# Normalised tokens through grouped attention and a routed mixture of experts

A Trainium2 kernel in raw Bass, and a series of changes to it. Each change is traced through the code, then its result is given.

The kernel normalises 1024 tokens, adds a shared expert and the top 4 of 16 routed experts for each token, and adds causal attention with 32 query heads in 8 groups. Five engine blocks run in parallel and are ordered only by semaphores that the code counts by hand. Routed tokens are laid out in 47 slots of 128 rows: GpSimd copies the slot's row numbers into `gidx`, an indirect DMA brings those rows of `xn_rows` into one of the two halves of `xg`, and TensorE transposes and multiplies them. `Steps` keeps a Python count of an engine's own increments: `did` attaches an increment of 1 to an instruction, and `wait` awaits `base + n`. Matmul results pass through the eight PSUM banks, which ScalarE and VectorE evacuate.

## The inputs

The reference program's inputs, by name, type and shape:

~~~text
L0_attn_x: float32 [4, 256, 512]
L0_attn_Wq: float32 [512, 512]
L0_attn_Wkv: float32 [512, 256]
L0_attn_Wo: float32 [512, 512]
L0_attn_bo: float32 [512]
L0_ffn_gate_w: float32 [16, 512]
L0_ffn_bias: float32 [16]
L0_ffn_Wg: float32 [16, 256, 512]
L0_ffn_Wu: float32 [16, 256, 512]
L0_ffn_Wd: float32 [16, 512, 256]
L0_ffn_Sg: float32 [256, 512]
L0_ffn_Su: float32 [256, 512]
L0_ffn_Sd: float32 [512, 256]
~~~

## The kernel

This version passes the check below. Parts that the changes do not touch are left out, as marked.

~~~python
from contextlib import ExitStack
import concourse.bass as bass
from concourse import mybir
F32 = mybir.dt.float32
F32R = mybir.dt.float32r
BF16 = mybir.dt.bfloat16
F16 = mybir.dt.float16
I32 = mybir.dt.int32
ALU = mybir.AluOpType
ACT = mybir.ActivationFunctionType
AX = mybir.AxisListType
P = 128
B, T, D = 4, 256, 512
NTOK = B * T
NT = NTOK // P
KD = D // P
H, G = 32, 8
HD = D // H
REP = H // G
QT = T // P
NE, TOPK, FI = 16, 4, 256
FK = FI // P
NSLOT = (TOPK * NTOK + (NE - TOPK) + NE * (P - 1)) // P
NBUF = 3
WCOLS = KD * 2 * FI + FK * D
GUC = KD * 2 * FI
VG = G * HD + NE
QROWS = 3 * HD
VCOL = 3 * HD + 1
QF = H * HD // P
SCALE = HD ** -0.5
BIG = 1.0e30
EPS = 1e-5
class Steps:
    def __init__(self, eng, sem):
        self.eng, self.sem, self.base, self.n = eng, sem, 0, 0
    def did(self, instruction):
        instruction.then_inc(self.sem, 1)
        self.n += 1
    def wait(self):
        self.eng.wait_ge(self.sem, self.base + self.n)
def block_program(nc, x, wqk, wvg, wo, bo, ebias, wexp, out):
    table = nc.dram_tensor("slot_table", [P, NSLOT * 2], F32, kind="Internal").ap()
    xn_rows = nc.dram_tensor("xn_rows", [NTOK, D], F32, kind="Internal").ap()
    q_parts = nc.dram_tensor("q_parts", [QF, P, 2, T], F32, kind="Internal").ap()
    k_parts = nc.dram_tensor("k_parts", [P, 2, NTOK], F32, kind="Internal").ap()
    y_rows = nc.dram_tensor("y_rows", [NSLOT * P, D], F32, kind="Internal").ap()
    ctx = ExitStack()
    with ctx:
        def sb(name, shape, dt):
            return ctx.enter_context(nc.sbuf_tensor(name, shape, dt))
        def sem(name):
            return ctx.enter_context(nc.semaphore(name))
        acc = sb("acc", [P, NT, D], F32)
        xn = sb("xn", [P, NT, D], F32)
        xT = sb("xT", [P, KD, NTOK], F32)
        wbuf = sb("wbuf", [P, NBUF, WCOLS], F32)
        wqk_sb = sb("wqk_sb", [P, KD, (H + G) * HD], F32)
        wvg_sb = sb("wvg_sb", [P, KD, VG], F32)
        wo_sb = sb("wo_sb", [P, KD, D], F32)
        bo_sb = sb("bo_sb", [P, D], F32)
        ebias_sb = sb("ebias_sb", [P, NE], F32)
        stage = sb("stage", [P, 2, QF, T], F32R)
        q_pack = sb("q_pack", [P, H // 2, T], F32R)
        k_pack = sb("k_pack", [P, B, T], F32R)
        v_pack = sb("v_pack", [P, NT, G, VCOL + 1], BF16)
        ident = sb("ident", [P, P], F32)
        ident_b = sb("ident_b", [P, P], BF16)
        mask_b = sb("mask_b", [P, P], BF16)
        before_b = sb("before_b", [P, P], BF16)
        ones_b = sb("ones_b", [P, P], BF16)
        ones_f = sb("ones_f", [P, NT * NE], F32)
        kcount = sb("kcount", [P, TOPK], F32)
        tile4 = sb("tile4", [P, NT], F32)
        lim = sb("lim", [P, NT - 1], F32)
        siota = sb("siota", [P, NSLOT], F32)
        zeros = sb("zeros", [P, NSLOT * 2], F32)
        gidx = sb("gidx", [P, 2], I32)
        gnone = sb("gnone", [P, 2], F32)
        xg = sb("xg", [P, 2, D], F32)
        xgT = sb("xgT", [P, 2, KD, P], F32)
        th = sb("th", [P, 2, FI], F32)
        zh = sb("zh", [P, FI], F32)
        zz = sb("zz", [P, 2, FI], F32)
        zT = sb("zT", [P, 2, FK, P], F32)
        ysb = sb("ysb", [P, 2, D], F32)
        pexp = wbuf[:, 0, 0:3072].rearrange("p (b n) -> p b n", b=2)
        phi = wbuf[:, 1, 0:1536].bitcast(F16).rearrange("p (b n) -> p b n", b=2)
        plo = wbuf[:, 2, 0:1536].bitcast(F16).rearrange("p (b n) -> p b n", b=2)
        negm = sb("negm", [P, 2 * QT, H], F32)
        negmT = sb("negmT", [QT * H, P], F32R)
        den = sb("den", [P, QT * REP], F32)
        csum = sb("csum", [P, QT * REP, HD], F32)
        ctxs = sb("ctxs", [P, QT, D], F32)
        ctxT = sb("ctxT", [P, QT, KD, P], F32)
        osb = ysb
        stats = sb("stats", [P, NT, 6], F32)
        mv = sb("mv", [P, NT, 2], F32)
        sm = sb("sm", [P, 7, NT], F32)
        vg_sb = sb("vg_sb", [P, NT, VG], F32)
        vres = sb("vres", [P, 2, NT, G * HD], F32)
        rt = sb("rt", [P, 14, NT, NE], F32)
        top8 = sb("top8", [P, NT, 8], F32)
        need = sb("need", [P, 6, NT], F32)
        mask16 = sb("mask16", [P, NT, NE], BF16)
        oh = sb("oh", [P, 4, NT, TOPK, NE], F32)
        ecount = sb("ecount", [P, 6, NE], F32)
        sgt = sb("sgt", [P, NE, NT - 1], F32)
        scmp = oh[:, 2:4].rearrange("p c t k e -> p (c t k e)")[:, 0:NSLOT * NE].rearrange("p (s e) -> p s e", e=NE)
        sexp = sb("sexp", [P, 2, NSLOT], F32)
        sexp_i = sb("sexp_i", [P, 5, NSLOT], I32)
        end_i = sb("end_i", [P, NE], I32)
        dest_f = sb("dest_f", [P, NT, TOPK], F32)
        dest_i = sb("dest_i", [P, NT, TOPK], I32)
        tpos_i = sb("tpos_i", [P, 4, NT, TOPK], I32)
        pair = sb("pair", [P, NT, TOPK, 2], F32)
        tab = sb("tab", [P, NSLOT, 2], F32)
        psum = ctx.enter_context(nc.psum_tensor("psum", [P, 8, 512], F32))
        def bank(i, cols=512):
            return psum[:, i, 0:cols]
        (const_ready, credit, sqrt_in, sqrt_done, dve_step, dve2, pool_step, xn_ready, xnT_ps, xnT_sb, xn_stored,
         vg_ps, vg_done, rexp_done, mask_ready, ranks_ps, slots_known, pair_ready, table_zero, scattered,
         table_back, bo_added, v_ready) = [sem(n) for n in (
            "const_ready credit sqrt_in sqrt_done dve_step dve2 pool_step xn_ready xnT_ps xnT_sb xn_stored "
            "vg_ps vg_done rexp_done mask_ready ranks_ps slots_known pair_ready table_zero scattered "
            "table_back bo_added v_ready").split()]
        (xt_ps, xt_sb, gu_ps, th_done, z_done, zt_ps, zt_sb, dn_ps, y_sb) = [sem(n) for n in (
# ... lines 128 to 142 left out
        def arrivals(e):
            return e // NBUF + 1 + (e % NBUF == NBUF - 1)
        PACKS = 18 * 16
        U0 = NT
        NU = NT + NSLOT
        block = ctx.enter_context(nc.Block())
        @block.sync
        def _(sp):
# ... lines 151 to 153 left out
            sp.dma_start(wvg_sb[:, :, :], wvg).then_inc(wvg_in, 16)
            sp.dma_start(ebias_sb[:, :], ebias.rearrange("(a n) -> a n", a=1).broadcast_to([P, NE])).then_inc(small_in, 16)
            sp.dma_start(bo_sb[:, :], bo.rearrange("(a n) -> a n", a=1).broadcast_to([P, D])).then_inc(small_in, 16)
            sp.dma_start(wbuf[:, NBUF - 1, :], wexp[NE]).then_inc(we_in[NBUF - 1], 16)
            sp.dma_start(wqk_sb[:, :, :], wqk).then_inc(wqk_in, 16)
            for t in range(NT):
                sp.wait_ge(xn_ready, t + 1)
                sp.dma_start(xn_rows[t * P:(t + 1) * P, :], xn[:, t, :]).then_inc(xn_stored, 16)
            for e in range(NBUF - 1):
                sp.dma_start(wbuf[:, e, :], wexp[e]).then_inc(we_in[e], 16)
# ... lines 164 to 167 left out
            for e in range(NBUF - 1, NE):
# ... lines 169 to 172 left out
                else:
                    last = sp.value_load(end_i[0:1, e - NBUF:e - NBUF + 1], min_val=1, max_val=NSLOT)
                    sp.wait_ge(dn_ps, last + U0)
                sp.dma_start(wbuf[:, e % NBUF, :], wexp[e]).then_inc(we_in[e % NBUF], 16)
            for e in (NE - 2, NE - 1):
# ... lines 178 to 184 left out
            with sp.Fori(0, B) as b:
                sp.wait_ge(st_ps, G * b + 1)
                for row, part in enumerate((0, 1, 0)):
                    for half in range(2):
                        base = 64 * half + HD * row
                        sp.dma_start(k_pack[base:base + HD, :, :].rearrange("r c t -> r (c t)").bitcast(F32),
                                     k_parts[bass.ds(2 * HD * b + half * HD, HD), part, :]).then_inc(packed, 16)
                for f in range(QF):
                    sp.wait_ge(lo_done, QF * b + (B + f + 3))
                    sp.dma_start(q_parts[f], stage[:, :, f, :].bitcast(F32)).then_inc(parts_out[f], 16)
                for f in range(QF):
                    sp.wait_ge(parts_out[f], 16 * b + 16)
                    for row, part in enumerate((0, 0, 1)):
                        base = 64 * (f // 2) + HD * row
                        sp.dma_start(q_pack[base:base + HD, 8 * (f % 2):8 * (f % 2) + 8, :].bitcast(F32),
                                     q_parts[f, :, part, :].rearrange("(h r) t -> r h t", r=HD)).then_inc(packed, 16)
                sp.wait_ge(nmT_sb, b + 1)
# ... lines 202 to 208 left out
            for qt in range(QT):
                sp.wait_ge(out_dma[qt], 16 * B + 1)
        @block.gpsimd
        def _(pool):
            own = Steps(pool, pool_step)
            pool.sem_inc(exp_done, 1)
            own.did(nc.gpsimd.memset(ident[:, :], 0.0))
            own.did(nc.gpsimd.memset(ident_b[:, :], 0.0))
            own.did(nc.gpsimd.memset(mask_b[:, :], 0.0))
            own.did(nc.gpsimd.memset(before_b[:, :], 1.0))
            own.did(nc.gpsimd.memset(zeros[:, :], 0.0))
            own.did(nc.gpsimd.memset(ones_b[:, :], 1.0))
            own.did(nc.gpsimd.memset(ones_f[:, :], 1.0))
            own.did(nc.gpsimd.memset(v_pack[:, :, :, :], 1.0))
            own.wait()
            for m in (ident, ident_b):
                own.did(nc.gpsimd.affine_select(out=m[:, :], in_=m[:, :], compare_op=ALU.not_equal, fill=1.0, base=0,
                                                pattern=[[-1, P]], channel_multiplier=1))
            own.did(nc.gpsimd.affine_select(out=mask_b[:, :], in_=mask_b[:, :], compare_op=ALU.is_ge, fill=-BIG, base=0,
                                            pattern=[[-1, P]], channel_multiplier=1))
            own.did(nc.gpsimd.affine_select(out=before_b[:, :], in_=before_b[:, :], compare_op=ALU.is_gt, fill=0.0, base=0,
                                            pattern=[[1, P]], channel_multiplier=-1))
            for m, step, base in ((kcount, 1, 1), (tile4, TOPK, 0), (lim, P, P), (siota, 1, 0)):
                own.did(nc.gpsimd.iota(m[:, :], pattern=[[step, m.shape[1]]], base=base, channel_multiplier=0,
                                       allow_small_or_imprecise_dtypes=True))
            for k in range(TOPK):
                own.did(nc.gpsimd.iota(pair[:, :, k, 0].bitcast(I32), pattern=[[P, NT]], base=0, channel_multiplier=1))
            own.wait()
            pool.dma_start(table, zeros[:, :]).then_inc(table_zero, 16)
            pool.sem_inc(const_ready, 1)
            pool.wait_ge(xn_ready, NT)
            pool.wait_ge(small_in, 32)
            nc.gpsimd.tensor_tensor(acc[:, :, :], acc[:, :, :],
                                    bo_sb[:, :].rearrange("p (a d) -> p a d", a=1).broadcast_to([P, NT, D]),
                                    ALU.add).then_inc(bo_added, 1)
            pool.wait_ge(table_zero, 16)
            pool.wait_ge(pair_ready, 1)
            for j in range(NT):
                for k in range(TOPK):
                    nc.gpsimd.indirect_dma_start(
                        out=table.rearrange("p (s c) -> (p s) c", c=2),
                        out_offset=bass.IndirectOffsetOnAxis(ap=tpos_i[:, 3, j, k:k + 1], axis=0),
                        in_=pair[:, j, k, :], in_offset=None).then_inc(scattered, 16)
            pool.wait_ge(table_back, 16)
            pool.wait_ge(xn_stored, 16 * NT)
            def gather(s, par, free):
                if free is not None:
                    pool.wait_ge(xt_ps, free)
                own.did(nc.gpsimd.tensor_copy(gidx[:, par:par + 1], tab[:, bass.ds(s, 1), 0].bitcast(I32)))
                own.wait()
                own.did(nc.gpsimd.tensor_tensor(gnone[:, par:par + 1], ones_f[:, 0:1], ones_f[:, 0:1], ALU.mult))
                nc.gpsimd.indirect_dma_start(
                    out=xg[:, par, :], out_offset=None, in_=xn_rows,
                    in_offset=bass.IndirectOffsetOnAxis(ap=gidx[:, par:par + 1], axis=0)).then_inc(xg_in[par], 16)
            gather(0, 0, None)
            gather(1, 1, None)
            n0 = own.n
            with pool.Fori(0, (NSLOT - 3) // 2) as i:
                own.base, own.n = n0 + 4 * i, 0
                gather(2 * i + 2, 0, 2 * i + 1)
                gather(2 * i + 3, 1, 2 * i + 2)
            own.base, own.n = 0, n0 + 2 * (NSLOT - 3)
            gather(NSLOT - 1, 0, NSLOT - 2)
            pool.wait_ge(y_out[0], 16 * ((NSLOT + 1) // 2))
            pool.wait_ge(y_out[1], 16 * (NSLOT // 2))
            pool.wait_ge(sh_sb, NT)
            for b in range(B):
                for g in range(G):
                    i = G * b + g
                    j, k = i // TOPK, i % TOPK
                    if k:
                        pool.wait_ge(comb[k - 1], 16 * (j + 1))
                    nc.gpsimd.indirect_dma_start(
                        out=acc[:, j, :], out_offset=None, in_=y_rows,
                        in_offset=bass.IndirectOffsetOnAxis(ap=dest_i[:, j, k:k + 1], axis=0),
                        compute_op=ALU.add).then_inc(comb[k], 16)
                    pool.wait_ge(exp_done, i + 2)
                    par = g % 2
                    first = pexp[:, par, 0:1024].rearrange("p (r q) -> p r q", r=REP)[:, :, 0:P]
                    second = pexp[:, par, 1024:1536].rearrange("p (r q) -> p r q", r=REP)
                    for m, block_ in enumerate((first, second)):
                        nc.gpsimd.affine_select(out=block_, in_=block_, compare_op=ALU.is_ge, fill=0.0, base=0,
                                                pattern=[[0, REP], [1, P]], channel_multiplier=-1).then_inc(masked, 1)
        @block.scalar
        def _(act):
            act.sem_inc(y_sb, 2)
            act.wait_ge(sqrt_in, 1)
            nc.scalar.activation(sm[:, 1, :], sm[:, 0, :], ACT.Sqrt).then_inc(sqrt_done, 1)
            for t in range(NT):
                act.wait_ge(xnT_ps, t + 1)
                nc.scalar.activation(xT[:, :, t * P:(t + 1) * P],
                                     bank(t % 2).rearrange("p (k n) -> p k n", k=KD), ACT.Copy).then_inc(xnT_sb, 1)
            for t in range(NT):
                act.wait_ge(vg_ps, t + 1)
                nc.scalar.activation(vg_sb[:, t, :], bank(2 + t % 2, VG), ACT.Copy).then_inc(vg_done, 1)
            act.wait_ge(vg_done, NT)
            nc.scalar.activation(rt[:, 0, :, :], vg_sb[:, :, G * HD:VG], ACT.Exp, scale=-1.0).then_inc(rexp_done, 1)
            def tanh(n, par):
                act.wait_ge(gu_ps, n + 1)
                act.wait_ge(z_done, n - 1)
                nc.scalar.activation(th[:, par, :], bank(4 + par, FI), ACT.Tanh, scale=0.5).then_inc(th_done, 1)
            def zt_evac(n, par):
                act.wait_ge(zt_ps, n + 1)
                nc.scalar.activation(zT[:, par, :, :], bank(3, FI).rearrange("p (k n) -> p k n", k=FK),
                                     ACT.Copy).then_inc(zt_sb, 1)
            def y_evac(n, s, par, count):
                act.wait_ge(dn_ps, n + 1)
                if count is not None:
                    act.wait_ge(y_out[par], count)
                nc.scalar.activation(ysb[:, par, :], bank(6 + par), ACT.Copy,
                                     scale=tab[:, bass.ds(s, 1), 1]).then_inc(y_sb, 1)
                act.wait_ge(y_sb, s + 3)
                act.dma_start(y_rows[bass.ds(s * P, P), :], ysb[:, par, :]).then_inc(y_out[par], 16)
            for n in range(NT):
                act.wait_ge(gu_ps, n + 1)
                if n >= 2:
                    act.wait_ge(z_done, n - 1)
                nc.scalar.activation(th[:, n % 2, :], bank(4 + n % 2, FI), ACT.Tanh, scale=0.5).then_inc(th_done, 1)
                if n:
                    zt_evac(n - 1, (n - 1) % 2)
# ... lines 329 to 331 left out
            for n in (U0 + 1, U0 + 2):
                tanh(n, n % 2)
                zt_evac(n - 1, (n - 1) % 2)
                y_evac(n - 1, n - 1 - U0, (n - 1) % 2, None)
            with act.Fori(0, (NSLOT - 3) // 2) as i:
                for q in range(2):
                    n = 2 * i + (U0 + 3 + q)
# ... lines 339 to 341 left out
            zt_evac(NU - 1, 0)
            y_evac(NU - 1, NSLOT - 1, 0, 16 * ((NSLOT - 1) // 2))
            for c in range(B):
                act.wait_ge(qk_ps, c + 1)
                nc.scalar.activation(stage[:, 0, c, :], bank(c % 2, T), ACT.Copy).then_inc(hi_done, 1)
            act.wait_ge(k_out, 16 * B)
            with act.Fori(0, B) as b:
                for f in range(QF):
                    act.wait_ge(qk_ps, QF * b + (B + f + 1))
                    if f == 0:
                        act.wait_ge(packed, PACKS * b + 1)
                    nc.scalar.activation(stage[:, 0, f, :], bank(f % 2, T), ACT.Copy).then_inc(hi_done, 1)
                act.wait_ge(nmT_ps, b + 1)
                nc.scalar.activation(negmT[:, :], psum[0:QT * H, 5, 0:P], ACT.Copy).then_inc(nmT_sb, 1)
                def high(g):
                    act.wait_ge(masked, 2 * (G * b + g + 1))
                    act.wait_ge(pv_ps, G * b + g + 1)
                    nc.scalar.activation(phi[:, g % 2, :], pexp[:, g % 2, :], ACT.Copy).then_inc(hi16_done, 1)
# ... lines 360 to 372 left out
        def _(dve):
            own = Steps(dve, dve_step)
            V = nc.vector
# ... lines 376 to 401 left out
            for t in range(NT):
                V.tensor_scalar(xn[:, t, :], acc[:, t, :], mv[:, t, 0:1], sm[:, 6, t:t + 1], ALU.subtract,
                                ALU.mult).then_inc(xn_ready, 1)
            def op(ins):
                own.did(ins)
                own.wait()
            def over_experts(a):
                return a.rearrange("p (t a) -> p t a", a=1).broadcast_to([P, NT, NE])
# ... lines 410 to 432 left out
            op(V.tensor_tensor(chosen, rt[:, 8, :, :], above, ALU.add))
            V.tensor_copy(mask16[:, :, :], chosen).then_inc(mask_ready, 1)
            own.did(V.tensor_tensor_scan(flat(rt[:, 10, :, :]), ones_f[:, :], flat(chosen), 0.0, ALU.mult, ALU.add))
            op(V.tensor_tensor(rt[:, 11, :, :], chosen, score, ALU.mult))
# ... lines 437 to 441 left out
            def per_choice(a):
                return a.rearrange("p t (a e) -> p t a e", a=1).broadcast_to([P, NT, TOPK, NE])
# ... lines 444 to 448 left out
            op(V.tensor_reduce(pair[:, :, :, 1], oh[:, 2], AX.X, ALU.add))
            dve.wait_ge(ranks_ps, 2)
            op(V.tensor_copy(ecount[:, 0, :], bank(1, NE)))
            by_limit = [P, NE, NT - 1]
# ... lines 453 to 481 left out
            def gated(n, par):
                dve.wait_ge(th_done, n + 1)
                if not isinstance(n, int) or n:
                    dve.wait_ge(z_done, n)
                own.did(V.scalar_tensor_tensor(out=zh[:, :], in0=th[:, par, :], scalar=1.0, in1=bank(4 + par, FI),
                                               op0=ALU.add, op1=ALU.mult))
                own.wait()
                V.scalar_tensor_tensor(out=zz[:, par, :], in0=zh[:, :], scalar=0.5, in1=psum[:, 4 + par, FI:2 * FI],
                                       op0=ALU.mult, op1=ALU.mult).then_inc(z_done, 1)
            def xt_evac(s, par):
                dve.wait_ge(xt_ps, s + 1)
                V.tensor_copy(xgT[:, par, :, :], bank(2).rearrange("p (k n) -> p k n", k=KD)).then_inc(xt_sb, 1)
            def shared_out(n):
                dve.wait_ge(dn_ps, n + 1)
                dve.wait_ge(bo_added, 1)
                V.tensor_tensor(acc[:, n, :], acc[:, n, :], bank(6 + n % 2), ALU.add).then_inc(sh_sb, 1)
            def zz_free(n):
                if not isinstance(n, int) or n >= 2:
                    dve.wait_ge(zt_ps, n - 1)
# ... lines 501 to 547 left out
            def low_part(n, f):
                dve.wait_ge(hi_done, n + 1)
                V.tensor_tensor(stage[:, 1, f, :], bank(f % 2, T), stage[:, 0, f, :].bitcast(F32),
                                ALU.subtract).then_inc(lo_done, 1)
# ... lines 552 to 554 left out
            with dve.Fori(0, B) as b:
# ... lines 556 to 558 left out
                for g in range(G):
                    for qt in range(QT):
# ... lines 561 to 563 left out
                        V.tensor_reduce(negm[:, qt, REP * g:REP * g + REP], s_, AX.X, ALU.max,
                                        negate=True).then_inc(negm_done, 1)
                def context(g):
                    dve.wait_ge(pv_ps, G * b + g + 3)
                    sums = bank(5, QT * REP * VCOL).rearrange("p (c n) -> p c n", c=QT * REP)
                    own.did(V.reciprocal(den[:, :], sums[:, :, VCOL - 1]))
                    V.tensor_reduce(csum[:, :, :], sums[:, :, 0:3 * HD].rearrange("p c (j d) -> p c d j", j=3), AX.X,
# ... lines 571 to 573 left out
                    V.tensor_tensor(ctxs[:, :, g * REP * HD:(g + 1) * REP * HD].rearrange("p a (r d) -> p a r d", r=REP),
                                    csum[:, :, :].rearrange("p (a r) d -> p a r d", a=QT),
                                    den[:, :].rearrange("p (a r c) -> p a r c", a=QT, c=1).broadcast_to([P, QT, REP, HD]),
                                    ALU.mult).then_inc(ctx_done, 1)
                    dve.wait_ge(ctx_done, G * b + g + 1)
                for g in range(G):
# ... lines 580 to 585 left out
                for qt in range(QT):
# ... lines 587 to 589 left out
                    V.tensor_tensor(osb[:, qt, :], acc[:, bass.ds(QT * b + qt, 1), :].rearrange("p a d -> p (a d)"),
                                    bank(qt), ALU.add).then_inc(out_sb, 1)
        @block.tensor
        def _(pe):
            MM, TR = nc.tensor.matmul, nc.tensor.transpose
# ... lines 595 to 598 left out
            for t in range(NT):
                pe.wait_ge(xn_ready, t + 1)
                if t >= 2:
                    pe.wait_ge(xnT_sb, t - 1)
                for k in range(KD):
                    last = TR(psum[:, t % 2, k * P:(k + 1) * P], xn[:, t, k * P:(k + 1) * P], ident[:, :])
                last.then_inc(xnT_ps, 1)
            pe.wait_ge(wvg_in, 16)
            for t in range(NT):
                pe.wait_ge(xnT_sb, t + 1)
                if t >= 2:
                    pe.wait_ge(vg_done, t - 1)
                for k in range(KD):
                    last = MM(bank(2 + t % 2, VG), xT[:, k, t * P:(t + 1) * P], wvg_sb[:, k, :], start=k == 0,
                              stop=k == KD - 1)
                last.then_inc(vg_ps, 1)
            def gate_up(n, par, lhs, weights):
                if not isinstance(n, int) or n >= 2:
                    pe.wait_ge(z_done, n - 1)
                for k in range(KD):
                    last = MM(bank(4 + par), lhs(k), weights(k * 2 * FI), start=k == 0, stop=k == KD - 1)
                last.then_inc(gu_ps, 1)
            def z_transpose(n, par):
                pe.wait_ge(z_done, n + 1)
                if not isinstance(n, int) or n >= 1:
                    pe.wait_ge(zt_sb, n)
                for k in range(FK):
                    last = TR(psum[:, 3, k * P:(k + 1) * P], zz[:, par, k * P:(k + 1) * P], ident[:, :])
                last.then_inc(zt_ps, 1)
            def down(n, par, weights):
                pe.wait_ge(zt_sb, n + 1)
                if not isinstance(n, int) or n >= U0:
                    pe.wait_ge(y_sb, n - U0 + 1)
                elif n >= 2:
                    pe.wait_ge(sh_sb, n - 1)
                for k in range(FK):
                    last = MM(bank(6 + par), zT[:, par, k, :], weights(GUC + k * D), start=k == 0, stop=k == FK - 1)
                last.then_inc(dn_ps, 1)
            def shared_w(c):
                return wbuf[:, NBUF - 1, c:c + 512]
            pe.wait_ge(we_in[NBUF - 1], 16)
            pe.wait_ge(vg_done, NT)
            pe.wait_ge(mask_ready, 1)
            all16 = mask16[:, :, :].rearrange("p t e -> p (t e)")
            MM(bank(0, NT * NE), before_b[:, :], all16, start=True, stop=False, skip_group_check=True)
            for i in range(NT - 1):
                last = MM(psum[:, 0, (i + 1) * NE:NT * NE].rearrange("p (t e) -> p t e", e=NE), ones_b[:, :],
                          mask16[:, i:i + 1, :].broadcast_to([P, NT - 1 - i, NE]), start=False,
                          stop=i == NT - 2, skip_group_check=True)
            last.then_inc(ranks_ps, 1)
            for i in range(NT):
                last = MM(bank(1, NE), ones_b[:, :], mask16[:, i, :], start=i == 0, stop=i == NT - 1)
            last.then_inc(ranks_ps, 1)
            for n in range(NT):
                if n:
                    z_transpose(n - 1, (n - 1) % 2)
                gate_up(n, n % 2, lambda k: xT[:, k, n * P:(n + 1) * P], shared_w)
                if n:
                    down(n - 1, (n - 1) % 2, shared_w)
            pe.wait_ge(slots_known, 1)
            def rows_transpose(s, par, count):
                pe.wait_ge(xg_in[par], count)
                if not isinstance(s, int) or s >= 1:
                    pe.wait_ge(xt_sb, s)
                for k in range(KD):
                    last = TR(psum[:, 2, k * P:(k + 1) * P], xg[:, par, k * P:(k + 1) * P], ident[:, :])
                last.then_inc(xt_ps, 1)
            def slot_weights(s):
                e = pe.value_load(sexp_i[0:1, 0, bass.ds(s, 1)], min_val=0, max_val=NE - 1)
                pl = pe.value_load(sexp_i[0:1, 4, bass.ds(s, 1)], min_val=0, max_val=NBUF - 1)
                pe.wait_ge(w_ready, e + 1)
                return lambda c: wbuf[:, bass.ds(pl, 1), c:c + 512].rearrange("p a n -> p (a n)")
            def slot_rows(par):
                return lambda k: xgT[:, par, k, :]
            rows_transpose(0, 0, 16)
            rows_transpose(1, 1, 16)
            z_transpose(U0 - 1, 1)
            weights = slot_weights(0)
            pe.wait_ge(xt_sb, 1)
            gate_up(U0, 0, slot_rows(0), weights)
            down(U0 - 1, 1, shared_w)
            pe.wait_ge(sh_sb, NT)
            def slot(s, par, more=None):
                n = s + U0
                if more is not None:
                    rows_transpose(s + 1, 1 - par, more)
                z_transpose(n - 1, 1 - par)
                now = slot_weights(s)
                pe.wait_ge(xt_sb, s + 1)
                gate_up(n, par, slot_rows(par), now)
                down(n - 1, 1 - par, slot_weights(s - 1))
            with pe.Fori(0, (NSLOT - 3) // 2) as i:
                slot(2 * i + 1, 1, 16 * i + 32)
                slot(2 * i + 2, 0, 16 * i + 32)
            slot(NSLOT - 2, 1, 16 * ((NSLOT + 1) // 2))
            slot(NSLOT - 1, 0)
            z_transpose(NU - 1, 0)
            down(NU - 1, 0, slot_weights(NSLOT - 1))
            pe.wait_ge(wqk_in, 16)
            pe.wait_ge(wo_in, 16)
            pe.wait_ge(v_ready, NT)
            pe.wait_ge(y_sb, NSLOT + 2)
            def project(n, f, first, col):
                pe.wait_ge(lo_done, n + 1)
                for k in range(KD):
                    last = MM(bank(f % 2, T), wqk_sb[:, k, col:col + P],
                              xT[:, k:k + 1, bass.ds(first, T)].rearrange("p a n -> p (a n)"), start=k == 0, stop=k == KD - 1)
                last.then_inc(qk_ps, 1)
            for c in range(B):
                project(c, c, c * T, QF * P)
            with pe.Fori(0, B) as b:
# ... lines 710 to 713 left out
                for g in range(G):
                    lo = 64 * (g // 4)
                    for qt in range(QT):
                        pe.wait_ge(negm_done, QT * (G * b + g) + qt + 1)
                        for pr in range(2):
                            dst = 6 + pr if qt == 0 else pr
                            for r in range(2):
                                MM(psum[:, dst, r * T:(r + 1) * T],
                                   q_pack[lo:lo + QROWS, REP * (g % 4) + 2 * pr + r, qt * P:(qt + 1) * P],
                                   k_pack[lo:lo + QROWS, g % 4, :], start=r == 0, stop=False, skip_group_check=True)
                            last = MM(psum[:, dst, :].rearrange("p (r n) -> p r n", r=2)[:, :, qt * P:(qt + 1) * P],
                                      ident_b[:, :], mask_b[:, :].rearrange("p (a n) -> p a n", a=1).broadcast_to([P, 2, P]),
                                      start=False, stop=True, skip_group_check=True)
                        last.then_inc(max_ps, 1)
                pe.wait_ge(negm_done, QT * G * (b + 1) + 2)
                pe.wait_ge(csum_done, G * b + 1)
                TR(psum[:, 5, 0:P], negm[:, :, :].rearrange("p a h -> p (a h)"), ident[:, :]).then_inc(nmT_ps, 1)
                pe.wait_ge(nm_in, 64 * (b + 1))
                def weighted(g):
# ... lines 733 to 735 left out
                    for qt in range(QT):
                        for r in range(REP):
                            c = (qt * REP + r) * VCOL
                            parts = [(p_, kt) for kt in range(qt + 1) for p_ in (phi, plo)]
                            for m, (p_, kt) in enumerate(parts):
                                col = r * T + qt * P if kt == 0 else 2 * 512 + r * P
                                last = MM(psum[:, 5, c:c + VCOL], p_[:, g % 2, col:col + P],
                                          v_pack[:, QT * (g % B) + kt, bass.ds(2 * b + g // B, 1), 0:VCOL].rearrange("p a n -> p (a n)"),
                                          start=m == 0, stop=m == len(parts) - 1, skip_group_check=True)
                    last.then_inc(pv_ps, 1)
                for g in range(G):
                    lo, h0 = 64 * (g // 4), REP * (g % 4)
# ... lines 748 to 752 left out
                    MM(psum[:, 4, :], k_pack[rows, g % 4, P:T], q_pack[rows, h0:h0 + REP, P:T],
                       start=True, stop=True).then_inc(st_ps, 1)
                    if g:
                        weighted(g - 1)
                weighted(G - 1)
                pe.wait_ge(ctx_done, G * (b + 1))
                for qt in range(QT):
                    for k in range(KD):
                        last = TR(psum[:, 6 + qt, k * P:(k + 1) * P], ctxs[:, qt, k * P:(k + 1) * P], ident[:, :])
                    last.then_inc(ct_ps, 1)
                for qt in range(QT):
                    pe.wait_ge(ct_sb, QT * b + qt + 1)
                    for k in range(KD):
                        last = MM(bank(qt), ctxT[:, qt, k, :], wo_sb[:, k, :], start=k == 0, stop=k == KD - 1)
                    last.then_inc(wo_ps, 1)
def kernel(**inputs):
    import concourse.bacc as bacc
# ... lines 770 to 772 left out
    def by_rows(w):
        return w.reshape(-1, P, w.shape[-1]).transpose(1, 0, 2)
# ... lines 775 to 793 left out
    args = [nc.dram_tensor(name, v.shape, mybir.dt.from_np(v.dtype), kind="ExternalInput").ap() for name, v in laid.items()]
    out = nc.dram_tensor("out", (NTOK, D), F32, kind="ExternalOutput").ap()
# ... lines 796 to 799 left out
~~~

## The check

Each version is built for the chip and then run in the instruction-level simulator with its race detector on. The run must end, and the outputs must be finite and agree with the reference within bounds. A version can fail by a data race (a PSUM bank conflict among them), a semaphore race, a deadlock, NaN or inf, wrong values, a read of memory that it has not written, or a refusal by the build. The simulator fills memory that was never written with NaN and refuses most reads of bytes that still belong to an earlier tile.

## Change 1, to the kernel above

~~~diff
--- before.py
+++ after.py
@@ -76,7 +76,6 @@
         siota = sb("siota", [P, NSLOT], F32)
         zeros = sb("zeros", [P, NSLOT * 2], F32)
         gidx = sb("gidx", [P, 2], I32)
-        gnone = sb("gnone", [P, 2], F32)
         xg = sb("xg", [P, 2, D], F32)
         xgT = sb("xgT", [P, 2, KD, P], F32)
         th = sb("th", [P, 2, FI], F32)
@@ -256,7 +255,7 @@
                     pool.wait_ge(xt_ps, free)
                 own.did(nc.gpsimd.tensor_copy(gidx[:, par:par + 1], tab[:, bass.ds(s, 1), 0].bitcast(I32)))
                 own.wait()
-                own.did(nc.gpsimd.tensor_tensor(gnone[:, par:par + 1], ones_f[:, 0:1], ones_f[:, 0:1], ALU.mult))
+                pool.wait_ge(xn_stored, 16 * NT)
                 nc.gpsimd.indirect_dma_start(
                     out=xg[:, par, :], out_offset=None, in_=xn_rows,
                     in_offset=bass.IndirectOffsetOnAxis(ap=gidx[:, par:par + 1], axis=0)).then_inc(xg_in[par], 16)
@@ -264,10 +263,10 @@
             gather(1, 1, None)
             n0 = own.n
             with pool.Fori(0, (NSLOT - 3) // 2) as i:
-                own.base, own.n = n0 + 4 * i, 0
+                own.base, own.n = n0 + 2 * i, 0
                 gather(2 * i + 2, 0, 2 * i + 1)
                 gather(2 * i + 3, 1, 2 * i + 2)
-            own.base, own.n = 0, n0 + 2 * (NSLOT - 3)
+            own.base, own.n = 0, n0 + NSLOT - 3
             gather(NSLOT - 1, 0, NSLOT - 2)
             pool.wait_ge(y_out[0], 16 * ((NSLOT + 1) // 2))
             pool.wait_ge(y_out[1], 16 * (NSLOT // 2))
~~~

The change deletes `gnone` and its `tensor_tensor` from `gather`, puts a wait on `xn_stored` in its place, and rewrites the `own.base` and `own.n` values around the loop. Two things are to be checked: whether `own.wait()` in each `gather` awaits exactly the count that `pool_step` reaches with that call's `tensor_copy`, and whether each indirect DMA reads `gidx` only after that copy has written it.

Before any `gather`, the GpSimd block calls `own.did` for 8 memsets, 4 `affine_select`s and 8 iotas, which makes 20. Each `gather` now counts only its `tensor_copy`, so the first two calls await 21 and 22, and `n0` is 22. `NSLOT` is 47, so the loop makes 22 trips of two gathers. On trip `i` the waits ask for `23 + 2 * i` and `24 + 2 * i`, and that many increments have been issued. After the loop `own.n` is 22 + 44 = 66, and the last call awaits 67 of 67. Every wait is met by its own copy.

Each awaited value is the sum of all increments issued so far, so `own.wait()` passes only once this call's copy has completed. The DMA is issued behind it. The added wait asks for 128, which the line above `gather` has already seen.

For overwriting, the copy for slot `s` from 2 on awaits `xt_ps` at `s - 1`. `rows_transpose(s - 2, ...)` signals that after awaiting `xg_in[par]` for the DMA that read the same `gidx` column.

Verdict: it passes the check.

Result: the version passed the check.

## Change 2, on top of change 1

~~~diff
--- before.py
+++ after.py
@@ -76,6 +76,7 @@
         siota = sb("siota", [P, NSLOT], F32)
         zeros = sb("zeros", [P, NSLOT * 2], F32)
         gidx = sb("gidx", [P, 2], I32)
+        gnone = sb("gnone", [P, 2], F32)
         xg = sb("xg", [P, 2, D], F32)
         xgT = sb("xgT", [P, 2, KD, P], F32)
         th = sb("th", [P, 2, FI], F32)
@@ -255,7 +256,6 @@
                     pool.wait_ge(xt_ps, free)
                 own.did(nc.gpsimd.tensor_copy(gidx[:, par:par + 1], tab[:, bass.ds(s, 1), 0].bitcast(I32)))
                 own.wait()
-                pool.wait_ge(xn_stored, 16 * NT)
                 nc.gpsimd.indirect_dma_start(
                     out=xg[:, par, :], out_offset=None, in_=xn_rows,
                     in_offset=bass.IndirectOffsetOnAxis(ap=gidx[:, par:par + 1], axis=0)).then_inc(xg_in[par], 16)
~~~

The change removes the `xn_stored` wait from inside `gather` and declares a buffer `gnone` that no instruction uses. Two things are to be checked: whether the `xn_stored` wait ahead of `gather` orders every write of `xn_rows` before every indirect DMA that reads it, and whether `own.wait()` alone orders the `tensor_copy` into `gidx` before the indirect DMA that now directly follows it.

The rows of `xn_rows` are written by SP in `sp.dma_start(xn_rows[t * P:(t + 1) * P, :], xn[:, t, :]).then_inc(xn_stored, 16)`, once for each of 8 tiles. The total is 128, so 128 is reached only when all eight stores have given their full 16. The Trainium skill's page "DMA: Bandwidth & Descriptors" states that the full 16 means all data landed. GpSimd passes `pool.wait_ge(xn_stored, 16 * NT)` above `def gather`, and all 47 indirect DMAs that read `xn_rows` are issued from that queue after it. Every read follows every write.

Each `gather` adds one to `pool_step`. Twenty increments precede the first, so the two calls ahead of the loop await 21 and 22. Trip `i` of 22 awaits `23 + 2 * i` and `24 + 2 * i`, and the last call awaits 67. Each number is the sum of everything issued, the current copy included, so `own.wait()` passes only after that copy has written `gidx`.

The DMA directly behind it reads the new indices. `gnone` only occupies 8 bytes per partition.

Verdict: it passes the check.

Result: the version passed the check.

## Change 3, on top of change 1

~~~diff
--- before.py
+++ after.py
@@ -637,23 +637,24 @@
                 return wbuf[:, NBUF - 1, c:c + 512]
             pe.wait_ge(we_in[NBUF - 1], 16)
             pe.wait_ge(vg_done, NT)
-            pe.wait_ge(mask_ready, 1)
-            all16 = mask16[:, :, :].rearrange("p t e -> p (t e)")
-            MM(bank(0, NT * NE), before_b[:, :], all16, start=True, stop=False, skip_group_check=True)
-            for i in range(NT - 1):
-                last = MM(psum[:, 0, (i + 1) * NE:NT * NE].rearrange("p (t e) -> p t e", e=NE), ones_b[:, :],
-                          mask16[:, i:i + 1, :].broadcast_to([P, NT - 1 - i, NE]), start=False,
-                          stop=i == NT - 2, skip_group_check=True)
-            last.then_inc(ranks_ps, 1)
-            for i in range(NT):
-                last = MM(bank(1, NE), ones_b[:, :], mask16[:, i, :], start=i == 0, stop=i == NT - 1)
-            last.then_inc(ranks_ps, 1)
             for n in range(NT):
                 if n:
                     z_transpose(n - 1, (n - 1) % 2)
                 gate_up(n, n % 2, lambda k: xT[:, k, n * P:(n + 1) * P], shared_w)
                 if n:
                     down(n - 1, (n - 1) % 2, shared_w)
+                if n == 3:
+                    pe.wait_ge(mask_ready, 1)
+                    all16 = mask16[:, :, :].rearrange("p t e -> p (t e)")
+                    MM(bank(0, NT * NE), before_b[:, :], all16, start=True, stop=False, skip_group_check=True)
+                    for i in range(NT - 1):
+                        last = MM(psum[:, 0, (i + 1) * NE:NT * NE].rearrange("p (t e) -> p t e", e=NE), ones_b[:, :],
+                                  mask16[:, i:i + 1, :].broadcast_to([P, NT - 1 - i, NE]), start=False,
+                                  stop=i == NT - 2, skip_group_check=True)
+                    last.then_inc(ranks_ps, 1)
+                    for i in range(NT):
+                        last = MM(bank(1, NE), ones_b[:, :], mask16[:, i, :], start=i == 0, stop=i == NT - 1)
+                    last.then_inc(ranks_ps, 1)
             pe.wait_ge(slots_known, 1)
             def rows_transpose(s, par, count):
                 pe.wait_ge(xg_in[par], count)
~~~

The change moves the `mask_ready` wait and the ranking matmuls that signal `ranks_ps` from before the shared-expert loop into it, after the work of `n == 3`. Two things are to be checked: whether banks 0 and 1 are free of other live data when the ranking matmuls write them, and whether the `z_done` counts awaited through `n == 3` can be reached before `ranks_ps` is signalled.

Banks 0 and 1 last held the transposes of `xn`. ScalarE copies them out and counts `xnT_sb`, and TensorE's `vg_ps` loop awaits that count up to 8. The shared-expert loop writes bank 3 in `z_transpose`, banks 4 and 5 in `gate_up`, and banks 6 and 7 in `down`. The ranking matmuls therefore find banks 0 and 1 free at their new place.

Up to and including `n == 3`, `z_transpose` asks for `z_done` at 1, 2 and 3. That semaphore is raised by the second `scalar_tensor_tensor` of `gated`, on VectorE. `gated` is defined below `dve.wait_ge(ranks_ps, 2)` in VectorE's program, so every call of it is issued after that wait.

The circle closes on the second pass. TensorE runs `gate_up` for `n = 0`, then parks in `z_transpose(0, 0)` at `pe.wait_ge(z_done, n + 1)`, with `z_done` 0 against 1. VectorE has signalled `mask_ready` and parks with `ranks_ps` 0 against 2. Both increments of `ranks_ps` now stand behind TensorE's parked wait. Neither engine can move, and the kernel deadlocks.

Verdict: it deadlocks.

Result: the version deadlocked.

~~~text
DeadlockException: Deadlock detected!
simulate(): machine quiescent with 47 timeline(s) still parked — deadlock:
  core 0 I-1255: parked on SemWait { wait: SyncWait { sync_type: semaphore, id: 115, ant_name: Some("ranks_ps"), wait_mode: sem_ge_imm, wait_value: Some(2), wait_reg: None }, receive_overhead_ns: 7 }
  core 0 I-1257: parked on DeviceAcquire { device: Engine { engine: DVE, component: WAIT_STAGE }, role: OTHER, parts: DeviceParts { mask: 65535, mode: 0 } }
  core 0 I-1259: parked on DeviceAcquire { device: Engine { engine: DVE, component: WAIT_STAGE }, role: OTHER, parts: DeviceParts { mask: 65535, mode: 0 } }
  core 0 I-1261: parked on DeviceAcquire { device: Engine { engine: DVE, component: WAIT_STAGE }, role: OTHER, parts: DeviceParts { mask: 65535, mode: 0 } }
[cut]
~~~

## Change 4, to the kernel above

~~~diff
--- before.py
+++ after.py
@@ -256,7 +256,7 @@
                     pool.wait_ge(xt_ps, free)
                 own.did(nc.gpsimd.tensor_copy(gidx[:, par:par + 1], tab[:, bass.ds(s, 1), 0].bitcast(I32)))
                 own.wait()
-                own.did(nc.gpsimd.tensor_tensor(gnone[:, par:par + 1], ones_f[:, 0:1], ones_f[:, 0:1], ALU.mult))
+                pool.wait_ge(xn_stored, 16 * NT)
                 nc.gpsimd.indirect_dma_start(
                     out=xg[:, par, :], out_offset=None, in_=xn_rows,
                     in_offset=bass.IndirectOffsetOnAxis(ap=gidx[:, par:par + 1], axis=0)).then_inc(xg_in[par], 16)
~~~

The change replaces the counted `tensor_tensor` into `gnone` inside `gather` with a wait on `xn_stored`, and leaves the lines that set `own.base` and `own.n` as they are. Two things are to be checked: whether the `xn_stored` count awaited in every `gather` is one the stores reach, and whether `n0 + 4 * i` and `n0 + 2 * (NSLOT - 3)` equal the `pool_step` increments made by those points.

SP stores eight tiles of `xn_rows`, each adding 16 to `xn_stored`, so the semaphore reaches 128. GpSimd already awaits 128 above `def gather`, and the semaphore stays there. The new wait passes in every call that reaches it.

The copy is now the only `own.did` in `gather`. Twenty increments precede it (8 memsets, 4 `affine_select`s, 8 iotas), so the two calls ahead of the loop await 21 and 22, and `n0` is 22. Trip 0 awaits 23 and 24, as issued. Trip 1 sets `own.base` to 22 + 4 = 26. Its first call, for slot 4, issues the 25th increment and then awaits 27. Only GpSimd's later instructions could add the missing two, and they stand behind this wait.

The DMA for slot 4 is never issued, so `xg_in[0]` stays at 32 while `rows_transpose(4, 0, 48)` awaits 48. TensorE stops, and ScalarE, VectorE and SP run out of work behind it. The line after the loop is wrong too: it sets 22 + 88 = 110 where 66 increments would stand. Trip 1 deadlocks before reaching it.

Verdict: it deadlocks.

Result: the version deadlocked.

~~~text
DeadlockException: Deadlock detected!
simulate(): machine quiescent with 5 timeline(s) still parked — deadlock:
  Core 0: PL waits for an instruction of its own.
  The program has branches, so an instruction said to be still to come may never run.
  Core 0: PL is stuck at I-577 (EventSemaphore, just before kernel.py:260): pool_step (Sem106) is 25 and must be >= 27. PL I-563 (TensorCopy, kernel.py:257) adds 1 on each pass of its loop, and PL is stuck in that loop at I-577; 2 more instructions would add to it.
  Core 0: SP is stuck at I-116 (DMACopy, kernel.py:176): dn_ps (Sem130) is 10 and must be >= 14. PE I-2162 (Matmult, kernel.py:635) adds 1 on each pass of its loop, and PE is stuck in that loop at I-3238; 4 more instructions would add to it.
[cut]
~~~
